# A change to a kernel

A Trainium2 kernel in raw Bass. Each change is traced through the code before it is run; then its result is given, and at the end why.

## The inputs

From the reference program:

~~~python
kernel_name = 'mk_gnn_resnorm_d2_gnn_r32_5c9825'
~~~

The reference program's inputs, by name, type and shape:

~~~text
x: float32 [96, 1024]
src: int32 [3168]
dst: int32 [3168]
edge_type_5: int32 [3168]
L0_gnn_edge_type_weights: float32 [4]
L0_gnn_wq: float32 [1024, 1024]
L0_gnn_bq: float32 [1024]
L0_gnn_wk: float32 [1024, 1024]
L0_gnn_bk: float32 [1024]
L0_gnn_wv: float32 [1024, 1024]
L0_gnn_bv: float32 [1024]
L0_gnn_wiq: float32 [1024, 1024]
L0_gnn_biq: float32 [1024]
L0_gnn_wik: float32 [1024, 1024]
L0_gnn_bik: float32 [1024]
L0_gnn_wiv: float32 [1024, 1024]
L0_gnn_biv: float32 [1024]
L0_gnn_wo: float32 [1024, 1024]
L0_gnn_bo: float32 [1024]
L1_gnn_W: float32 [1024, 1024]
L1_gnn_a: float32 [1, 2048]
~~~

## The kernel

This version passes the check below. Parts that the changes do not touch are left out, as marked.

~~~python
import concourse.bass as bass
from concourse import mybir
from contextlib import ExitStack
def build(nc, x, src, dst, edge_type_5, etw, wq, bq, wk, bk, wv, bv, wiq, biq, wik, bik, wiv, biv, wo, bo,
          gat_w, gat_a, out):
    f32, bf16, i32 = mybir.dt.float32, mybir.dt.bfloat16, mybir.dt.int32
    ALU, ACT, AX = mybir.AluOpType, mybir.ActivationFunctionType, mybir.AxisListType
    N, F = x.shape
    P = 128
    KC = F // P
    HEADS, HD = 16, F // 16
    HALF = F // 2
    SCALE = HD ** -0.5
    EC = 32
    EP = src.shape[0] // EC
    EG = 4
    NEG = -1.0e30
    EPS = 1e-5
    TR = 256
    TPM = F // TR
    NRAW, NWT = 6, 6
    STREAM = [wq, wk, wiq, wik, wv, wiv, wo]
    TILES = TPM * len(STREAM)
# ... lines 24 to 30 stand in the diff
    with ctx:
        def sb(name, shape, dt=f32):
            return ctx.enter_context(nc.sbuf_tensor(name, shape, dt))
        def ps(name):
            return ctx.enter_context(nc.psum_tensor(name, [P, 512], f32))
        def sem(name):
            return ctx.enter_context(nc.semaphore(name))
        raw = sb("raw", [P, NRAW, KC * TR])
        wt = sb("wt", [P, NWT, KC * TR])
        gat_w_sb = sb("gat_w_sb", [P, KC, F])
        x_nodes = sb("x_nodes", [N, F])
# ... lines 42 to 46 left out
        q2T = sb("q2T", [P, KC, N])
        k2T = sb("k2T", [P, KC, N])
        v2 = sb("v2", [N, F])
        probs = sb("probs", [N, HEADS, N])
        probsT = sb("probsT", [N, HEADS, N])
        mixed = sb("mixed", [N, F])
        gat_a_all = sb("gat_a_all", [P, 2, F])
# ... lines 54 to 59 stand in the diff
        ident = sb("ident", [P, P])
        NB = 7
        bias_rows = sb("bias_rows", [NB * KC, P])
        biasT = sb("biasT", [P, NB * KC])
        small = sb("small", [P, 256])
        edge_rows_i = sb("edge_rows_i", [EC, 3, EP], i32)
        edge_rows = sb("edge_rows", [EC, 3, EP])
        edge_rows_b = sb("edge_rows_b", [EC, 2, EP], bf16)
        edge_cols = sb("edge_cols", [EP, 3, EC])
        edge_work = sb("edge_work", [EP, 5, EC])
# ... lines 70 to 73 left out
        chunk_base = sb("chunk_base", [EP, EC])
# ... lines 75 to 80 left out
        countT = sb("countT", [N, N])
        absentT = sb("absentT", [N, N])
        etw_all = sb("etw_all", [N, 4])
        etw_a = sb("etw_a", [N, 4])
        etw_soft = sb("etw_soft", [N, 4])
        gz = sb("gz", [N, 5, N])
# ... lines 87 to 93 left out
        x_band = scratch[0:N, :]
        junk = scratch
        oT = qT
        yT = vT
        x1 = x_nodes
# ... lines 99 to 104 left out
        wide = [ps(f"wide{i}") for i in range(2)]
        misc = [ps(f"misc{i}") for i in range(4)]
        raw_in = [sem(f"raw_in{i}") for i in range(NRAW)]
        x_in, bias_in, edge_in, etw_in = sem("x_in"), sem("bias_in"), sem("edge_in"), sem("etw_in")
        first_in = [sem(f"first_in{j}") for j in range(2)]
        gat_w_in = [sem(f"gat_w_in{g}") for g in range(4)]
        gat_a_in, out_done = sem("gat_a_in"), sem("out_done")
        wt_ready, tile_done = sem("wt_ready"), sem("tile_done")
        acc_read, wide_read = sem("acc_read"), sem("wide_read")
        x_band_ready = sem("x_band_ready")
        ident_ready, xT_psum, xT_ready, bias_psum, bias_ready = (
            sem("ident_ready"), sem("xT_psum"), sem("xT_ready"), sem("bias_psum"), sem("bias_ready"))
        pool_const, edge_conv, edge_psum, edge_cols_ready, keys_placed = (
            sem("pool_const"), sem("edge_conv"), sem("edge_psum"), sem("edge_cols_ready"), sem("keys_placed"))
        keys_psum, keys_compared, kept_ready, hot_ready, val_ready = (
            sem("keys_psum"), sem("keys_compared"), sem("kept_ready"), sem("hot_ready"), sem("val_ready"))
        latest_psum, latest_read, count_psum, count_ready = (
            sem("latest_psum"), sem("latest_read"), sem("count_psum"), sem("count_ready"))
        etw_pre, etw_ln, mask_ready = sem("etw_pre"), sem("etw_ln"), sem("mask_ready")
        scores_psum, masked_ready, probs_ready, probsT_psum, probsT_ready = (
            sem("scores_psum"), sem("masked_ready"), sem("probs_ready"), sem("probsT_psum"),
# ... lines 126 to 145 stand in the diff
            return (head % 2) * 2 + head // 8
        def slot_of(head):
            return (head // 2) % 4
        HEADS_OF = [[hh for hh in range(HEADS) if bank_of(hh) == b] for b in range(4)]
        HEAD_ORDER = [hh for b in range(4) for hh in HEADS_OF[b]]
# ... lines 151 to 154 left out
        def _(sp):
# ... lines 156 to 180 left out
            def load_gat_w(g):
                if g == 0:
                    sp.wait_ge(count_psum, 1)
                    sp.wait_ge(latest_psum, EC // EG)
# ... lines 185 to 188 left out
            sp.dma_start(x_nodes[:, :], x).then_inc(x_in, 16)
# ... lines 190 to 194 left out
            for half in range(2):
                sp.wait_ge(final_ready, half + 1)
                sp.dma_start(out[:, half * HALF:(half + 1) * HALF],
                             final[:, half * HALF:(half + 1) * HALF]).then_inc(out_done, 16)
            sp.wait_ge(out_done, 32)
        @block.gpsimd
        def _(pool):
            links = [0]
            def link(ins):
# ... lines 204 to 211 stand in the diff
            for m, b in enumerate((bq, bk, bv, bo)):
                pool.dma_start(bias_rows[KC * m:KC * m + KC, :].rearrange("k (a d) -> k a d", a=4),
                               b.rearrange("(a k d) -> k a d", a=4, k=KC)).then_inc(bias_in, 16)
            for m, b in enumerate((biq, bik)):
                pool.dma_start(bias_rows[KC * (4 + m):KC * (5 + m), :],
                               b.rearrange("(k p) -> k p", p=P)).then_inc(bias_in, 16)
            for g in range(2):
                pool.dma_start(bias_rows[KC * 6 + 4 * g:KC * 6 + 4 * g + 4, :]
                               .rearrange("k (a d) -> k a d", a=4),
                               biv.rearrange("(g a k d) -> g k a d", g=2, a=4, k=4)[g]
                               ).then_inc(bias_in, 16)
            pool.dma_start(etw_all[:, :], etw.rearrange("(o n) -> o n", o=1).to_broadcast([N, 4])
                           ).then_inc(etw_in, 16)
# ... lines 225 to 230 stand in the diff
                           allow_small_or_imprecise_dtypes=True)
            nc.gpsimd.iota(chunk_base[:, :], pattern=[[4, EC]], base=3, channel_multiplier=0,
                           allow_small_or_imprecise_dtypes=True)
            nc.gpsimd.affine_select(out=later[:, :], in_=later[:, :], compare_op=ALU.is_gt, fill=0.0,
                                    base=0, pattern=[[1, EP]], channel_multiplier=-1)
            nc.gpsimd.affine_select(out=diag3[:, :], in_=diag3[:, :], compare_op=ALU.not_equal, fill=3.0,
                                    base=0, pattern=[[-1, N]], channel_multiplier=1).then_inc(pool_const, 1)
            pool.wait_ge(edge_in, 48)
            nc.gpsimd.tensor_copy(edge_rows[:, :, :], edge_rows_i[:, :, :]).then_inc(edge_conv, 1)
# ... lines 240 to 246 left out
            pool.wait_ge(edge_cols_ready, 1)
            pool.wait_ge(pool_const, 1)
            for k, hot in enumerate((src_hot, dst_hot)):
                link(nc.gpsimd.tensor_tensor(hot, node_ids[:, :].rearrange("p (c n) -> p c n", c=1)
                                        .to_broadcast([EP, EC, N]),
                                        edge_cols[:, k, :].rearrange("p (c n) -> p c n", n=1)
                                        .to_broadcast([EP, EC, N]), ALU.subtract))
                nc.gpsimd.tensor_scalar(hot, hot, 0.0, None, ALU.is_equal).then_inc(hot_ready, 1)
            pool.wait_ge(hot_ready, 2)
            pool.wait_ge(kept_ready, 1)
            nc.gpsimd.tensor_tensor(dst_val, dst_hot,
                                    edge_work[:, 4, :].rearrange("p (c n) -> p c n", n=1)
# ... lines 259 to 267 stand in the diff
                    ins = nc.gpsimd.tensor_tensor(wsum[:, :], first, gat_w_sb[:, k, :], ALU.add)
                    if k < KC - 1:
# ... lines 270 to 275 stand in the diff
            def link(ins):
                links[0] += 1
                ins.then_inc(act_chain, 1)
                act.wait_ge(act_chain, links[0])
            nc.scalar.preload_act_table_set("natural_log_exp_and_others")
            for g in range(2):
# ... lines 282 to 287 stand in the diff
            link(nc.scalar.activation(etw_a[:, :], etw_a[:, :], ACT.Exp))
            nc.scalar.activation(etw_a[:, :], etw_a[:, :], ACT.Ln, bias=1.0).then_inc(etw_ln, 1)
            act.wait_ge(bias_ready, 1)
            dest = {T_WQ: (qT, 0), T_WK: (kT, 1), T_WIQ: (q2T, 4), T_WIK: (k2T, 5), T_WV: (vT, 2)}
            def evacuate(tile, turn):
# ... lines 293 to 295 left out
                for j in range(2):
                    chunk = 4 * j + t if m in BANDED_OUT else 2 * t + j
                    last = nc.scalar.activation(to[:, chunk, :], acc[turn % 2][:, j * N:(j + 1) * N],
                                                ACT.Identity,
                                                bias=biasT[:, KC * brow + chunk:KC * brow + chunk + 1])
                last.then_inc(acc_read, 1)
            def exps(b):
                act.wait_ge(masked_ready, b + 1)
                for hh in HEADS_OF[b]:
                    nc.scalar.activation(probs[:, hh, :], probs[:, hh, :], ACT.Exp,
                                         bias=col(NMAX + 4 * b + slot_of(hh)),
                                         accum_out=col(ROWSUM + hh)).then_inc(probs_ready, 1)
            for tile in range(T_WIV):
                if tile > T_WV:
                    exps(tile - T_WV - 1)
                evacuate(tile, tile)
            exps(3)
            for b in range(4):
# ... lines 314 to 346 stand in the diff
            def link(ins):
                links[0] += 1
                ins.then_inc(dve_chain, 1)
                dve.wait_ge(dve_chain, links[0])
            arrived = [0] * NRAW
            def transpose_tile(tile):
                m, slot, to = matrix_of(tile), tile % NRAW, tile % NWT
                arrived[slot] += 0 if tile == 0 else 128 if m == T_WO else 64
                if arrived[slot]:
                    dve.wait_ge(raw_in[slot], arrived[slot])
                if tile >= NWT:
                    dve.wait_ge(tile_done, tile - NWT + 1)
                for j in range(2):
                    if tile == 0:
                        dve.wait_ge(first_in[j], 64)
                    if m in BANDED_OUT:
                        i = raw[:, slot, :].rearrange("p (A j i) -> p j A i", j=2, i=256)[:, j]
                        o = wt[:, to, :].rearrange("p (k j A b) -> p j A k b", k=KC, j=2, b=32)[:, j]
                    else:
                        i = raw[:, slot, :].rearrange("p (j c i) -> p j c i", j=2, i=256)[:, j]
                        o = wt[:, to, :].rearrange("p (k j c b) -> p j c k b", k=KC, j=2, b=32)[:, j]
                    nc.vector.transpose(o, i).then_inc(wt_ready, 1)
            def compare_keys(g):
                dve.wait_ge(keys_psum, g + 1)
                if g:
                    dve.wait_ge(keys_compared, g)
                for j in range(EG):
                    c = EG * g + j
                    last = nc.vector.scalar_tensor_tensor(
                        out=junk[0:EP, j * EP:(j + 1) * EP], in0=misc[g % 2][0:EP, j * EP:(j + 1) * EP],
                        scalar=edge_work[:, 0, c:c + 1], in1=later[:, :], op0=ALU.is_equal, op1=ALU.mult,
                        accum_out=edge_work[:, 1, c:c + 1])
                last.then_inc(keys_compared, 1)
            def read_latest(g):
                dve.wait_ge(latest_psum, g + 1)
                nc.vector.tensor_reduce(latest_g[:, g, :], misc[2 + g % 2][0:N, 0:EG * N].rearrange(
                    "p (c n) -> p n c", c=EG), AX.X, ALU.max).then_inc(latest_read, 1)
            def build_mask():
                dve.wait_ge(latest_read, EC // EG)
                link(nc.vector.tensor_reduce(latest[:, :], latest_g[:, :, :].rearrange("p g n -> p n g"),
                                             AX.X, ALU.max))
                link(nc.vector.tensor_tensor(latest[:, :], latest[:, :], diag3[:, :], ALU.max))
                link(nc.vector.tensor_copy(latest_i[:, :], latest[:, :]))
                link(nc.vector.tensor_single_scalar(latest_i[:, :], latest_i[:, :], 3, op=ALU.bitwise_and))
                link(nc.vector.tensor_copy(mask_part[:, :], latest_i[:, :]))
                dve.wait_ge(etw_ln, 1)
                nc.vector.scalar_tensor_tensor(out=etw_soft[:, :], in0=etw_all[:, :], scalar=0.0,
                                               in1=etw_a[:, :], op0=ALU.max, op1=ALU.add)
                link(nc.vector.tensor_scalar(mask[:, :], latest[:, :], 2.5, NEG, ALU.is_lt, ALU.mult))
                for w in range(4):
                    link(nc.vector.tensor_scalar(gz[:, 0, :], mask_part[:, :], float(w),
                                                 etw_soft[:, w:w + 1], ALU.is_equal, ALU.mult))
                    ins = nc.vector.tensor_tensor(mask[:, :], mask[:, :], gz[:, 0, :], ALU.add)
                    if w < 3:
                        link(ins)
                    else:
                        ins.then_inc(mask_ready, 1)
            def mask_scores(b):
                dve.wait_ge(scores_psum, b + 1)
                for hh in HEADS_OF[b]:
                    s = slot_of(hh)
                    last = nc.vector.scalar_tensor_tensor(
                        out=probs[:, hh, :], in0=misc[b][0:N, s * N:(s + 1) * N], scalar=SCALE,
                        in1=mask[:, :], op0=ALU.mult, op1=ALU.add)
                link(last)
                heads = probs[:, HEADS_OF[b][0]:HEADS_OF[b][-1] + 1:2, :]
                nc.vector.tensor_reduce(col(NMAX + 4 * b, 4), heads, AX.X, ALU.max, negate=True
                                        ).then_inc(masked_ready, 1)
            def statistics(halves):
                for half in range(2):
                    ins = nc.vector.bn_stats(col(STAT + 6 * half, 6), halves(half))
# ... lines 418 to 491 stand in the diff
                heads = acc[g][0:N, :].rearrange("p (a e f d) -> p e a f d", a=4, e=2, f=2)
                inv = col(ROWINV + 8 * g, 8).rearrange("p (a e f d) -> p e a f d", a=4, e=2, f=1)
                for e in range(2):
                    nc.vector.tensor_tensor(to[:, e], heads[:, e], inv[:, e].to_broadcast([N, 4, 2, 32]),
                                            ALU.mult).then_inc(mixed_ready, 1)
            def evacuate_oT(g):
                dve.wait_ge(oT_psum, g + 1)
                nc.vector.tensor_tensor(
                    oT[:, 4 * g:4 * g + 4, :], misc[g][:, 0:4 * N].rearrange("p (c n) -> p c n", c=4),
                    biasT[:, 6 * KC + 4 * g:6 * KC + 4 * g + 4].rearrange("p (c n) -> p c n", n=1)
                    .to_broadcast([P, 4, N]), ALU.add).then_inc(oT_ready, 1)
            def residual_1(b):
                dve.wait_ge(tile_done, T_WO + 2 * b + 2)
                for i in range(4):
                    chunk = 4 * (i % 2) + 2 * b + i // 2
                    nc.vector.scalar_tensor_tensor(
# ... lines 508 to 519 stand in the diff
            dve.wait_ge(y_psum, 2)
            statistics(lambda half: wide[half][0:N, :])
            nc.vector.tensor_scalar(col(NEGM), col(AGG), -1.0, None, ALU.mult).then_inc(neg_mean_ready, 1)
            dve.wait_ge(dots_psum, 1)
            link(nc.vector.tensor_copy(logit_parts[:, :], misc[0][0:N, 0:4]))
# ... lines 525 to 538 stand in the diff
            link(nc.vector.scalar_tensor_tensor(out=gz[:, 3, :], in0=gz[:, 0, :], scalar=0.1,
# ... lines 540 to 545 stand in the diff
            link(nc.vector.tensor_scalar(col(INV + 1), misc[3][0:N, 0:1], EPS, None, ALU.add))
            nc.vector.reciprocal(col(INV), col(INV + 1)).then_inc(inv_ready, 1)
# ... lines 548 to 563 stand in the diff
                                        ALU.mult).then_inc(final_ready, 1)
        @block.tensor
        def _(pe):
            pe.wait_ge(ident_ready, 1)
            pe.wait_ge(x_band_ready, 1)
            for k in range(KC):
                last = nc.tensor.transpose(misc[k // 4][:, (k % 4) * N:(k % 4 + 1) * N], x_band[:, k * P:(k + 1) * P],
# ... lines 571 to 580 stand in the diff
                                               ident[0:EC, 0:EC])
                last.then_inc(edge_psum, 1)
            def column_products(tile, rhs):
                turn = tile
                m, slot = matrix_of(tile), tile % NWT
                if turn >= 2:
                    pe.wait_ge(acc_read, turn - 1)
                for j in range(2):
                    pe.wait_ge(wt_ready, 2 * tile + j + 1)
                    for k in range(KC):
                        last = nc.tensor.matmul(acc[turn % 2][:, j * N:(j + 1) * N],
                                                wt[:, slot, k * TR + j * P:k * TR + (j + 1) * P],
                                                rhs[:, k, :], start=(k == 0), stop=(k == KC - 1))
                last.then_inc(tile_done, 1)
            def row_products(tile, lhsT):
                slot, t = tile % NWT, tile % TPM
                pe.wait_ge(wt_ready, 2 * tile + 2)
                for k in range(KC):
                    last = nc.tensor.matmul(wide[t // 2][0:N, (t % 2) * TR:(t % 2 + 1) * TR],
                                            lhsT[:, k, :], wt[:, slot, k * TR:(k + 1) * TR],
                                            start=(k == 0), stop=(k == KC - 1))
                last.then_inc(tile_done, 1)
            def spread_keys(g):
                if g >= 2:
                    pe.wait_ge(keys_compared, g - 1)
                span = slice(g * EG * EP, (g + 1) * EG * EP)
                nc.tensor.matmul(misc[g % 2][0:EP, 0:EG * EP], times_n[:, :], key_src[:, span],
                                 start=True, stop=False)
                nc.tensor.matmul(misc[g % 2][0:EP, 0:EG * EP], times_1[:, :], key_dst[:, span],
                                 start=False, stop=True).then_inc(keys_psum, 1)
            def latest_edges(g):
                if g >= 2:
                    pe.wait_ge(latest_read, g - 1)
                for j in range(EG):
                    last = nc.tensor.matmul(misc[2 + g % 2][0:N, j * N:(j + 1) * N], src_hot[:, EG * g + j, :],
                                            dst_val[:, EG * g + j, :], start=True, stop=True)
                last.then_inc(latest_psum, 1)
            sources = {T_WQ: xT, T_WK: xT, T_WIQ: qT, T_WIK: kT, T_WV: xT}
            pe.wait_ge(xT_ready, 2)
            for tile in range(T_WIV):
                if tile == T_WIQ:
                    pe.wait_ge(acc_read, T_WK)
                if tile == T_WIK:
# ... lines 624 to 636 stand in the diff
                if 10 <= tile < 14:
                    latest_edges(2 * (tile - 10))
                    latest_edges(2 * (tile - 10) + 1)
                if tile == T_WV - 2:
                    for c in range(EC):
                        last = nc.tensor.matmul(wide[0][0:N, 0:N], dst_hot[:, c, :], src_hot[:, c, :],
                                                start=(c == 0), stop=(c == EC - 1))
                    last.then_inc(count_psum, 1)
                if tile == T_WV:
                    pe.wait_ge(acc_read, T_WV)
                    pe.wait_ge(keys_compared, EC // EG)
                    pe.wait_ge(latest_read, EC // EG)
                    for b in range(4):
                        for hh in HEADS_OF[b]:
                            rows = slice(HD * (hh % 2), HD * (hh % 2) + HD)
                            last = nc.tensor.matmul(misc[b][0:N, slot_of(hh) * N:(slot_of(hh) + 1) * N],
# ... lines 653 to 665 stand in the diff
                pe.wait_ge(wide_read, g + 1)
                for hh in range(8 * g, 8 * g + 8):
                    last = nc.tensor.matmul(acc[g][0:N, (hh % 8) * HD:(hh % 8 + 1) * HD],
                                            probsT[:, 4 * bank_of(hh) + slot_of(hh), :],
                                            v2[:, hh * HD:(hh + 1) * HD], start=True, stop=True)
                last.then_inc(mix_psum, 1)
            def transpose_mixed(g):
                pe.wait_ge(mixed_ready, 2 * g + 2)
                for k in range(4):
                    last = nc.tensor.transpose(misc[g][:, k * N:(k + 1) * N],
                                               mixed[:, (4 * g + k) * P:(4 * g + k + 1) * P],
                                               ident[0:N, 0:N])
                last.then_inc(oT_psum, 1)
            def project(t, g):
# ... lines 680 to 682 left out
                for j in range(2):
                    i = 2 * (t % 2) + j
                    for k in range(4 * g, 4 * g + 4):
                        at = k * TR + j * P
                        last = nc.tensor.matmul(misc[2 + t // 2][:, i * N:(i + 1) * N],
                                                wt[:, tile % NWT, at:at + P], oT[:, k, :],
                                                start=(i == 0 and k == 0), stop=(k == KC - 1),
                                                skip_group_check=True)
# ... lines 691 to 696 stand in the diff
            mix_heads(0)
            row_products(T_WIV + 3, vT)
            transpose_mixed(0)
# ... lines 700 to 709 left out
            def graph_products(half, ks, start=False):
                for k in ks:
                    nc.tensor.matmul(acc[half][0:N, :], yT[:, k, :],
                                     gat_w_sb[:, k, half * HALF:(half + 1) * HALF],
                                     start=(start and k == ks[0]), stop=False)
            def subtract_mean(half):
                nc.tensor.matmul(acc[half][0:N, :], mean_rows[:, :], wsum[:, half * HALF:(half + 1) * HALF],
                                 start=False, stop=True).then_inc(h_psum, 1)
            for g in range(4):
                pe.wait_ge(gat_w_in[g], 64)
            pe.wait_ge(yT_ready, 4)
            graph_products(0, (0, 4, 1, 5), start=True)
            pe.wait_ge(yT_ready, 8)
            for k in range(KC):
                last = nc.tensor.transpose(wide[k // 4][0:N, (k % 4) * P:(k % 4 + 1) * P], yT[:, k, :],
                                           ident[:, :])
                if k % 4 == 3:
                    last.then_inc(y_psum, 1)
            graph_products(0, (2, 6, 3, 7))
            pe.wait_ge(wa_sum_ready, 1)
            nc.tensor.matmul(misc[0][0:N, 2:4], ones[:, :], wa_sum[:, :], start=True, stop=True)
            for k in range(KC):
# ... lines 732 to 758 stand in the diff
def kernel(**inputs):
    import numpy as _np
    import concourse.bacc as _bacc
# ... lines 762 to 773 left out
~~~

## The check

Each version is built for the chip and then run in the instruction-level simulator with its race detector on. The run must end, and the outputs must be finite and agree with the reference within bounds. A version can fail by a data race, a semaphore race, a deadlock, NaN or inf, wrong values, a read of memory that it has not written, or a refusal by the build. The simulator fills memory that was never written with NaN and refuses most reads of bytes that still belong to an earlier tile.

## Change 1, to the kernel above

~~~diff
--- before.py
+++ after.py
@@ -24,7 +24,7 @@
     T_WQ, T_WK, T_WIQ, T_WIK, T_WV, T_WIV, T_WO = [TPM * m for m in range(7)]
     BANDED_OUT = (T_WQ, T_WK, T_WV, T_WO)
     GAT_W_AFTER = (T_WIV + 1, T_WIV + 3, T_WO + 1, T_WO + 3)
-    DOTS_AFTER = (T_WIV + 3, T_WO + 1, T_WO + 3)
+    DOTS_AFTER = (T_WIV + 2, T_WO, T_WO + 2)
     def matrix_of(tile):
         return tile - tile % TPM
     ctx = ExitStack()
@@ -54,6 +54,7 @@
         wsum = sb("wsum", [P, F])
         wa = sb("wa", [P, 2, KC])
         wa_sum = sb("wa_sum", [P, 2])
+        wa_prod = sb("wa_prod", [P, F])
         ones = sb("ones", [P, N])
         mean_rows = sb("mean_rows", [P, N])
         logit_parts = sb("logit_parts", [N, 4])
@@ -126,20 +127,20 @@
             sem("probsT_ready"))
         mix_psum, mixed_ready, oT_psum, oT_ready = (
             sem("mix_psum"), sem("mixed_ready"), sem("oT_psum"), sem("oT_ready"))
-        yT_ready, y_psum, var_ready, rstd_guess, x1_ready = (
-            sem("yT_ready"), sem("y_psum"), sem("var_ready"), sem("rstd_guess"),
-            sem("x1_ready"))
+        yT_ready, y_psum, var_ready, x1_ready = (
+            sem("yT_ready"), sem("y_psum"), sem("var_ready"), sem("x1_ready"))
         wsum_ready, wa_ready, wa_sum_ready, neg_mean_ready, mean_psum, mean_rows_ready, rstd_ready = (
             sem("wsum_ready"), sem("wa_ready"), sem("wa_sum_ready"), sem("neg_mean_ready"),
             sem("mean_psum"), sem("mean_rows_ready"), sem("rstd_ready"))
         h_psum, h_ready, dots_psum, logits_ready, spread_psum, gexp_in, gexp_out, adj_ready = (
             sem("h_psum"), sem("h_ready"), sem("dots_psum"), sem("logits_ready"), sem("spread_psum"),
             sem("gexp_in"), sem("gexp_out"), sem("adj_ready"))
+        wa_prod_ready, wa1_ready, pow_ready = sem("wa_prod_ready"), sem("wa1_ready"), sem("pow_ready")
         agg_psum, degree_psum = sem("agg_psum"), sem("degree_psum")
         inv_ready, elu_done, final_ready = sem("inv_ready"), sem("elu_done"), sem("final_ready")
         pool_chain, dve_chain, act_chain = sem("pool_chain"), sem("dve_chain"), sem("act_chain")
-        STAT, AGG, VEPS, LNV, GUESS, SQ, RSTD, NEGM = 0, 12, 14, 15, 16, 17, 18, 19
-        ROWSUM, ROWINV, NMAX, DOTS, AL, INV, ONE = 32, 48, 64, 80, 84, 86, 90
+        STAT, AGG, VEPS, RSTD, NEGM, MHALF = 0, 12, 14, 18, 19, 20
+        ROWSUM, ROWINV, NMAX, DOTS, AL, INV = 32, 48, 64, 80, 84, 86
         def col(c, w=1, p=N):
             return small[0:p, c:c + w]
         def bank_of(head):
@@ -204,8 +205,6 @@
                 links[0] += 1
                 ins.then_inc(pool_chain, 1)
                 pool.wait_ge(pool_chain, links[0])
-            for k, e in enumerate((src, dst, edge_type_5)):
-                pool.dma_start(edge_rows_i[:, k, :], e.rearrange("(c e) -> c e", c=EC)).then_inc(edge_in, 16)
             link(nc.gpsimd.memset(ident[:, :], 0.0))
             nc.gpsimd.affine_select(out=ident[:, :], in_=ident[:, :], compare_op=ALU.not_equal, fill=1.0,
                                     base=0, pattern=[[-1, P]], channel_multiplier=1).then_inc(ident_ready, 1)
@@ -225,6 +224,7 @@
             link(nc.gpsimd.memset(later[:, :], 1.0))
             link(nc.gpsimd.memset(diag3[:, :], 0.0))
             nc.gpsimd.memset(ones[:, :], 1.0)
+            nc.gpsimd.memset(small[:, MHALF:MHALF + 1], -0.5)
             nc.gpsimd.memset(times_n[:, :], float(N))
             nc.gpsimd.memset(times_1[:, :], 1.0)
             nc.gpsimd.iota(node_ids[:, :], pattern=[[1, N]], base=0, channel_multiplier=0,
@@ -259,9 +259,14 @@
                                     .to_broadcast([EP, EC, N]), ALU.mult).then_inc(val_ready, 1)
             pool.dma_start(gat_a_all[:, :, :].rearrange("p a n -> p (a n)"), gat_a.to_broadcast([P, 2 * F])
                            ).then_inc(gat_a_in, 16)
+            pool.wait_ge(gat_a_in, 16)
             for g in range(4):
                 pool.wait_ge(gat_w_in[g], 64)
                 for k in (2 * g, 2 * g + 1):
+                    if k:
+                        pool.wait_ge(wa1_ready, k)
+                    nc.gpsimd.tensor_tensor(wa_prod[:, :], gat_w_sb[:, k, :], gat_a_all[:, 1, :], ALU.mult
+                                            ).then_inc(wa_prod_ready, 1)
                     if k == 0:
                         continue
                     first = gat_w_sb[:, 0, :] if k == 1 else wsum[:, :]
@@ -270,6 +275,9 @@
                         link(ins)
                     else:
                         ins.then_inc(wsum_ready, 1)
+            for turn in range(2):
+                pool.wait_ge(var_ready, turn + 1)
+                nc.gpsimd.tensor_tensor(col(RSTD), col(VEPS), col(MHALF), ALU.pow).then_inc(rstd_ready, 1)
         @block.scalar
         def _(act):
             links = [0]
@@ -282,6 +290,8 @@
                 act.wait_ge(xT_psum, g + 1)
                 nc.scalar.activation(xT[:, 4 * g:4 * g + 4, :], misc[g][:, 0:4 * N].rearrange(
                     "p (c n) -> p c n", c=4), ACT.Copy).then_inc(xT_ready, 1)
+            for k, e in enumerate((src, dst, edge_type_5)):
+                act.dma_start(edge_rows_i[:, k, :], e.rearrange("(c e) -> c e", c=EC)).then_inc(edge_in, 16)
             act.wait_ge(bias_psum, 1)
             nc.scalar.activation(biasT[:, :], misc[2][:, 0:NB * KC], ACT.Copy).then_inc(bias_ready, 1)
             act.wait_ge(etw_pre, 1)
@@ -314,33 +324,40 @@
                 act.wait_ge(probsT_psum, b + 1)
                 nc.scalar.activation(probsT[:, 4 * b:4 * b + 4, :], quarter(misc[b], N), ACT.Copy
                                      ).then_inc(probsT_ready, 1)
+            def add_up(k):
+                act.wait_ge(wa_prod_ready, k + 1)
+                nc.scalar.activation(wa_prod[:, :], wa_prod[:, :], ACT.Copy, accum_out=wa[:, 1, k:k + 1]
+                                     ).then_inc(wa1_ready, 1)
+            add_up(0)
+            add_up(1)
             for half in range(2):
                 act.wait_ge(tile_done, T_WIV + 2 * half + 2)
                 nc.scalar.activation(v2[:, half * HALF:(half + 1) * HALF], wide[half][0:N, :], ACT.Copy
                                      ).then_inc(wide_read, 1)
-            act.wait_ge(var_ready, 1)
-            link(nc.scalar.activation(col(LNV), col(VEPS), ACT.Ln))
-            nc.scalar.activation(col(GUESS), col(LNV), ACT.Exp, scale=-0.5).then_inc(rstd_guess, 1)
+                add_up(2 + half)
+            for k in range(4, KC):
+                add_up(k)
             act.wait_ge(mean_psum, 1)
             nc.scalar.activation(mean_rows[:, :], misc[1][:, 0:N], ACT.Copy).then_inc(mean_rows_ready, 1)
-            act.wait_ge(gexp_in, 1)
-            nc.scalar.activation(gz[:, 2, :], gz[:, 1, :], ACT.Exp).then_inc(gexp_out, 1)
             act.wait_ge(rstd_ready, 1)
-            for half in range(2):
+            def evacuate_h(half):
                 act.wait_ge(h_psum, half + 1)
                 nc.scalar.activation(h[:, half * HALF:(half + 1) * HALF], acc[half][0:N, :], ACT.Copy,
                                      scale=col(RSTD)).then_inc(h_ready, 1)
-            act.wait_ge(inv_ready, 1)
-            for half in range(2):
+            def elu_parts(half):
                 act.wait_ge(agg_psum, half + 1)
                 span = slice(half * HALF, (half + 1) * HALF)
                 nc.scalar.activation(elu_e[:, span], wide[half][0:N, :], ACT.Exp, scale=col(INV)
                                      ).then_inc(elu_done, 1)
                 nc.scalar.activation(elu_r[:, span], wide[half][0:N, :], ACT.Relu, scale=col(INV)
                                      ).then_inc(elu_done, 1)
-            act.wait_ge(var_ready, 2)
-            link(nc.scalar.activation(col(LNV), col(VEPS), ACT.Ln))
-            nc.scalar.activation(col(GUESS), col(LNV), ACT.Exp, scale=-0.5).then_inc(rstd_guess, 1)
+            act.wait_ge(gexp_in, 1)
+            nc.scalar.activation(gz[:, 2, :], gz[:, 1, :], ACT.Exp).then_inc(gexp_out, 1)
+            evacuate_h(0)
+            act.wait_ge(inv_ready, 1)
+            elu_parts(0)
+            evacuate_h(1)
+            elu_parts(1)
         @block.vector
         def _(dve):
             links = [0]
@@ -418,74 +435,14 @@
                 link(ins)
                 link(nc.vector.bn_aggr(col(AGG, 2), small[0:N, STAT:STAT + 12]))
                 nc.vector.tensor_scalar(col(VEPS), col(AGG + 1), EPS, None, ALU.add).then_inc(var_ready, 1)
-            def finish_rstd(turn):
-                dve.wait_ge(rstd_guess, turn + 1)
-                link(nc.vector.scalar_tensor_tensor(out=col(SQ), in0=col(GUESS), scalar=col(GUESS),
-                                                    in1=col(VEPS), op0=ALU.mult, op1=ALU.mult))
-                link(nc.vector.tensor_scalar(col(SQ), col(SQ), -0.5, 1.5, ALU.mult, ALU.add))
-                nc.vector.tensor_tensor(col(RSTD), col(SQ), col(GUESS), ALU.mult).then_inc(rstd_ready, 1)
-                dve.wait_ge(rstd_ready, turn + 1)
-            dve.wait_ge(x_in, 16)
-            nc.vector.tensor_copy(x_band[:, :].rearrange("p (k a d) -> p a k d", k=KC, a=4),
-                                  x_nodes[:, :].rearrange("p (a k d) -> p a k d", k=KC, a=4)
-                                  ).then_inc(x_band_ready, 1)
-            transpose_tile(0)
-            dve.wait_ge(etw_in, 16)
-            nc.vector.scalar_tensor_tensor(out=etw_a[:, :], in0=etw_all[:, :], scalar=-1.0,
-                                           in1=etw_all[:, :], op0=ALU.mult, op1=ALU.min).then_inc(etw_pre, 1)
-            dve.wait_ge(edge_psum, 1)
-            nc.vector.tensor_copy(edge_cols[:, :, :], misc[3][0:EP, 0:3 * EC].rearrange(
-                "p (k c) -> p k c", k=3)).then_inc(edge_cols_ready, 1)
-            dve.wait_ge(edge_cols_ready, 1)
-            dve.wait_ge(pool_const, 1)
-            nc.vector.scalar_tensor_tensor(out=edge_work[:, 0, :], in0=edge_cols[:, 0, :], scalar=float(N),
-                                           in1=edge_cols[:, 1, :], op0=ALU.mult, op1=ALU.add)
-            link(nc.vector.tensor_scalar(edge_work[:, 2, :], edge_cols[:, 2, :], 0.0, 4.0, ALU.is_equal,
-                                         ALU.mult))
-            link(nc.vector.tensor_tensor(edge_work[:, 2, :], edge_work[:, 2, :], edge_cols[:, 2, :], ALU.add))
-            link(nc.vector.tensor_tensor(edge_work[:, 3, :], edge_work[:, 2, :], chunk_base[:, :], ALU.add))
             def products_with_a(g):
                 dve.wait_ge(gat_w_in[g], 64)
                 for k in (2 * g, 2 * g + 1):
-                    for side in range(2):
-                        if products[0]:
-                            dve.wait_ge(wa_ready, products[0])
-                        nc.vector.scalar_tensor_tensor(
-                            out=junk[:, :], in0=gat_w_sb[:, k, :], scalar=1.0, in1=gat_a_all[:, side, :],
-                            op0=ALU.mult, op1=ALU.mult, accum_out=wa[:, side, k:k + 1]
-                            ).then_inc(wa_ready, 1)
-                        products[0] += 1
-            products = [0]
-            for tile in range(1, TILES):
-                transpose_tile(tile)
-                if tile in DOTS_AFTER:
-                    if tile == DOTS_AFTER[0]:
-                        dve.wait_ge(gat_a_in, 16)
-                    products_with_a(DOTS_AFTER.index(tile))
-                if tile == 3:
-                    dve.wait_ge(xT_ready, 2)
-                if 4 <= tile < 8:
-                    compare_keys(2 * (tile - 4))
-                    compare_keys(2 * (tile - 4) + 1)
-                if tile == 7:
-                    dve.wait_ge(keys_compared, EC // EG)
-                    nc.vector.scalar_tensor_tensor(out=edge_work[:, 4, :], in0=edge_work[:, 1, :],
-                                                   scalar=0.5, in1=edge_work[:, 3, :], op0=ALU.is_lt,
-                                                   op1=ALU.mult).then_inc(kept_ready, 1)
-                if 12 <= tile < 16:
-                    read_latest(2 * (tile - 12))
-                    read_latest(2 * (tile - 12) + 1)
-                if tile == 16:
-                    dve.wait_ge(count_psum, 1)
-                    nc.vector.tensor_copy(countT[:, :], wide[0][0:N, 0:N]).then_inc(count_ready, 1)
-                    dve.wait_ge(count_ready, 1)
-                    nc.vector.tensor_scalar(absentT[:, :], countT[:, :], 0.5, NEG, ALU.is_lt, ALU.mult)
-                    build_mask()
-                    dve.wait_ge(mask_ready, 1)
-                if 19 <= tile < 23:
-                    mask_scores(tile - 19)
-            dve.wait_ge(probs_ready, HEADS)
-            link(nc.vector.reciprocal(col(ROWINV, HEADS), col(ROWSUM, HEADS)))
+                    if k:
+                        dve.wait_ge(wa_ready, k)
+                    nc.vector.scalar_tensor_tensor(
+                        out=junk[:, :], in0=gat_w_sb[:, k, :], scalar=1.0, in1=gat_a_all[:, 0, :],
+                        op0=ALU.mult, op1=ALU.mult, accum_out=wa[:, 0, k:k + 1]).then_inc(wa_ready, 1)
             def divide_mix(g):
                 dve.wait_ge(mix_psum, g + 1)
                 to = mixed[:, g * HALF:(g + 1) * HALF].rearrange("p (e f a d) -> p e a f d", e=2, f=2, a=4)
@@ -508,12 +465,61 @@
                         out=yT[:, chunk, :], in0=misc[2 + b][:, i * N:(i + 1) * N],
                         scalar=biasT[:, 3 * KC + chunk:3 * KC + chunk + 1], in1=xT[:, chunk, :],
                         op0=ALU.add, op1=ALU.add).then_inc(yT_ready, 1)
-            divide_mix(0)
-            evacuate_oT(0)
+            def edge_columns():
+                dve.wait_ge(etw_in, 16)
+                nc.vector.scalar_tensor_tensor(out=etw_a[:, :], in0=etw_all[:, :], scalar=-1.0,
+                                               in1=etw_all[:, :], op0=ALU.mult, op1=ALU.min).then_inc(etw_pre, 1)
+                dve.wait_ge(edge_psum, 1)
+                nc.vector.tensor_copy(edge_cols[:, :, :], misc[3][0:EP, 0:3 * EC].rearrange(
+                    "p (k c) -> p k c", k=3)).then_inc(edge_cols_ready, 1)
+                dve.wait_ge(edge_cols_ready, 1)
+                dve.wait_ge(pool_const, 1)
+                nc.vector.scalar_tensor_tensor(out=edge_work[:, 0, :], in0=edge_cols[:, 0, :], scalar=float(N),
+                                               in1=edge_cols[:, 1, :], op0=ALU.mult, op1=ALU.add)
+                link(nc.vector.tensor_scalar(edge_work[:, 2, :], edge_cols[:, 2, :], 0.0, 4.0, ALU.is_equal,
+                                             ALU.mult))
+                link(nc.vector.tensor_tensor(edge_work[:, 2, :], edge_work[:, 2, :], edge_cols[:, 2, :], ALU.add))
+                link(nc.vector.tensor_tensor(edge_work[:, 3, :], edge_work[:, 2, :], chunk_base[:, :], ALU.add))
+            for tile in range(1, TILES):
+                transpose_tile(tile)
+                if tile == T_WO + 1:
+                    dve.wait_ge(probs_ready, HEADS)
+                    link(nc.vector.reciprocal(col(ROWINV, HEADS), col(ROWSUM, HEADS)))
+                    divide_mix(0)
+                    evacuate_oT(0)
+                if tile in DOTS_AFTER:
+                    if tile == DOTS_AFTER[0]:
+                        dve.wait_ge(gat_a_in, 16)
+                    products_with_a(DOTS_AFTER.index(tile))
+                if tile == 2:
+                    edge_columns()
+                    dve.wait_ge(xT_ready, 2)
+                if 5 <= tile < 9:
+                    compare_keys(2 * (tile - 5))
+                    compare_keys(2 * (tile - 5) + 1)
+                if tile == 8:
+                    dve.wait_ge(keys_compared, EC // EG)
+                    nc.vector.scalar_tensor_tensor(out=edge_work[:, 4, :], in0=edge_work[:, 1, :],
+                                                   scalar=0.5, in1=edge_work[:, 3, :], op0=ALU.is_lt,
+                                                   op1=ALU.mult).then_inc(kept_ready, 1)
+                if 12 <= tile < 16:
+                    read_latest(2 * (tile - 12))
+                    read_latest(2 * (tile - 12) + 1)
+                if tile == 16:
+                    dve.wait_ge(count_psum, 1)
+                    nc.vector.tensor_copy(countT[:, :], wide[0][0:N, 0:N]).then_inc(count_ready, 1)
+                    dve.wait_ge(count_ready, 1)
+                    nc.vector.tensor_scalar(absentT[:, :], countT[:, :], 0.5, NEG, ALU.is_lt, ALU.mult)
+                    build_mask()
+                    dve.wait_ge(mask_ready, 1)
+                if tile == T_WV + 3:
+                    for b in range(4):
+                        mask_scores(b)
             divide_mix(1)
             evacuate_oT(1)
             products_with_a(3)
-            dve.wait_ge(wa_ready, 2 * KC)
+            dve.wait_ge(wa_ready, KC)
+            dve.wait_ge(wa1_ready, KC)
             nc.vector.tensor_reduce(wa_sum[:, :], wa[:, :, :], AX.X, ALU.add).then_inc(wa_sum_ready, 1)
             residual_1(0)
             residual_1(1)
@@ -525,14 +531,9 @@
             dve.wait_ge(neg_mean_ready, 1)
             link(nc.vector.scalar_tensor_tensor(out=col(DOTS, 2), in0=logit_parts[:, 2:4], scalar=col(NEGM),
                                                 in1=logit_parts[:, 0:2], op0=ALU.mult, op1=ALU.add))
-            finish_rstd(0)
+            dve.wait_ge(rstd_ready, 1)
             nc.vector.tensor_scalar(col(AL, 2), col(DOTS, 2), col(RSTD), None, ALU.mult
                                     ).then_inc(logits_ready, 1)
-            for half in range(2):
-                nc.vector.tensor_scalar(
-                    x1[:, :].rearrange("p (a k d) -> p k a d", a=4, k=KC)[:, 4 * half:4 * half + 4],
-                    wide[half][0:N, :].rearrange("p (k a d) -> p k a d", k=4, a=4),
-                    col(AGG), col(RSTD), ALU.subtract, ALU.mult).then_inc(x1_ready, 1)
             dve.wait_ge(logits_ready, 1)
             dve.wait_ge(spread_psum, 1)
             link(nc.vector.tensor_scalar(gz[:, 0, :], misc[2][0:N, 0:N], col(AL + 1), None, ALU.add))
@@ -540,6 +541,11 @@
                                                 in1=gz[:, 0, :], op0=ALU.mult, op1=ALU.max))
             nc.vector.scalar_tensor_tensor(out=gz[:, 1, :], in0=gz[:, 3, :], scalar=-1.0, in1=absentT[:, :],
                                            op0=ALU.mult, op1=ALU.add).then_inc(gexp_in, 1)
+            for half in range(2):
+                nc.vector.tensor_scalar(
+                    x1[:, :].rearrange("p (a k d) -> p k a d", a=4, k=KC)[:, 4 * half:4 * half + 4],
+                    wide[half][0:N, :].rearrange("p (k a d) -> p k a d", k=4, a=4),
+                    col(AGG), col(RSTD), ALU.subtract, ALU.mult).then_inc(x1_ready, 1)
             dve.wait_ge(gexp_out, 1)
             nc.vector.tensor_tensor(gz[:, 4, :], gz[:, 2, :], countT[:, :], ALU.mult).then_inc(adj_ready, 1)
             dve.wait_ge(degree_psum, 1)
@@ -548,16 +554,17 @@
             def y2_half(half):
                 return y2[:, half * HALF:(half + 1) * HALF]
             def residual_2(half):
-                dve.wait_ge(elu_done, 2 * half + 2)
+                dve.wait_ge(elu_done, 2 * half + 1)
                 span = slice(half * HALF, (half + 1) * HALF)
                 link(nc.vector.scalar_tensor_tensor(out=y2_half(half), in0=elu_e[:, span], scalar=1.0,
                                                     in1=x1[:, span], op0=ALU.min, op1=ALU.add))
+                dve.wait_ge(elu_done, 2 * half + 2)
                 link(nc.vector.scalar_tensor_tensor(out=y2_half(half), in0=elu_r[:, span], scalar=-1.0,
                                                     in1=y2_half(half), op0=ALU.add, op1=ALU.add))
                 return y2_half(half)
             dve.wait_ge(x1_ready, 2)
             statistics(residual_2)
-            finish_rstd(1)
+            dve.wait_ge(rstd_ready, 2)
             for half in range(2):
                 span = slice(half * HALF, (half + 1) * HALF)
                 nc.vector.tensor_scalar(final[:, span], y2_half(half), col(AGG), col(RSTD), ALU.subtract,
@@ -571,10 +578,11 @@
                                            ident[0:N, 0:N])
                 if k % 4 == 3:
                     last.then_inc(xT_psum, 1)
-            def small_transposes():
+            def transpose_biases():
                 pe.wait_ge(bias_in, 16 * 8)
                 nc.tensor.transpose(misc[2][:, 0:NB * KC], bias_rows[:, :], ident[0:NB * KC, 0:NB * KC]
                                     ).then_inc(bias_psum, 1)
+            def transpose_edges():
                 pe.wait_ge(edge_conv, 1)
                 for k in range(3):
                     last = nc.tensor.transpose(misc[3][0:EP, k * EC:(k + 1) * EC], edge_rows[:, k, :],
@@ -624,13 +632,15 @@
                     pe.wait_ge(acc_read, T_WIQ)
                 column_products(tile, sources[matrix_of(tile)])
                 if tile == 0:
-                    small_transposes()
-                if tile == 2:
+                    transpose_biases()
+                if tile == 1:
+                    transpose_edges()
+                if tile == 3:
                     pe.wait_ge(keys_placed, 2)
                     pe.wait_ge(pool_const, 1)
-                if 2 <= tile < 6:
-                    spread_keys(2 * (tile - 2))
-                    spread_keys(2 * (tile - 2) + 1)
+                if 3 <= tile < 7:
+                    spread_keys(2 * (tile - 3))
+                    spread_keys(2 * (tile - 3) + 1)
                 if tile == 10:
                     pe.wait_ge(val_ready, 1)
                     pe.wait_ge(hot_ready, 2)
@@ -653,13 +663,6 @@
                                                     q2T[rows, hh // 2, :], k2T[rows, hh // 2, :],
                                                     start=True, stop=True)
                         last.then_inc(scores_psum, 1)
-            pe.wait_ge(masked_ready, 4)
-            for b in range(4):
-                for hh in HEADS_OF[b]:
-                    pe.wait_ge(probs_ready, HEAD_ORDER.index(hh) + 1)
-                    last = nc.tensor.transpose(misc[b][0:N, slot_of(hh) * N:(slot_of(hh) + 1) * N],
-                                               probs[:, hh, :], ident[0:N, 0:N])
-                last.then_inc(probsT_psum, 1)
             pe.wait_ge(acc_read, T_WIV)
             pe.wait_ge(count_ready, 1)
             def mix_heads(g):
@@ -691,6 +694,13 @@
                 if g == 1:
                     last.then_inc(tile_done, 1)
             row_products(T_WIV, vT)
+            pe.wait_ge(masked_ready, 4)
+            for b in range(4):
+                for hh in HEADS_OF[b]:
+                    pe.wait_ge(probs_ready, HEAD_ORDER.index(hh) + 1)
+                    last = nc.tensor.transpose(misc[b][0:N, slot_of(hh) * N:(slot_of(hh) + 1) * N],
+                                               probs[:, hh, :], ident[0:N, 0:N])
+                last.then_inc(probsT_psum, 1)
             row_products(T_WIV + 1, vT)
             row_products(T_WIV + 2, vT)
             pe.wait_ge(probsT_ready, 4)
@@ -732,27 +742,29 @@
                 last = nc.tensor.matmul(misc[0][0:N, 0:2], yT[:, k, :],
                                         wa[:, :, k], start=(k == 0), stop=(k == KC - 1))
             last.then_inc(dots_psum, 1)
-            graph_products(1, (0, 1), start=True)
             pe.wait_ge(neg_mean_ready, 1)
             nc.tensor.matmul(misc[1][:, 0:N], col(NEGM).to_broadcast([N, P]), ident[0:N, 0:N],
                              start=True, stop=True).then_inc(mean_psum, 1)
-            graph_products(1, (2, 3))
+            graph_products(1, (0, 1), start=True)
             pe.wait_ge(logits_ready, 1)
             nc.tensor.matmul(misc[2][0:N, 0:N], col(AL).to_broadcast([N, N]), ident[0:N, 0:N],
                              start=True, stop=True).then_inc(spread_psum, 1)
             pe.wait_ge(mean_rows_ready, 1)
             pe.wait_ge(wsum_ready, 1)
             subtract_mean(0)
-            graph_products(1, (4, 5, 6, 7))
-            subtract_mean(1)
+            graph_products(1, (2, 3, 4))
+            def aggregate(half):
+                pe.wait_ge(h_ready, half + 1)
+                nc.tensor.matmul(wide[half][0:N, :], gz[:, 4, :], h[:, half * HALF:(half + 1) * HALF],
+                                 start=True, stop=True).then_inc(agg_psum, 1)
             pe.wait_ge(adj_ready, 1)
             nc.tensor.matmul(misc[3][0:N, 0:1], gz[:, 4, :], ones[0:N, 0:1], start=True, stop=True
                              ).then_inc(degree_psum, 1)
             pe.wait_ge(x1_ready, 2)
-            for half in range(2):
-                pe.wait_ge(h_ready, half + 1)
-                nc.tensor.matmul(wide[half][0:N, :], gz[:, 4, :], h[:, half * HALF:(half + 1) * HALF],
-                                 start=True, stop=True).then_inc(agg_psum, 1)
+            aggregate(0)
+            graph_products(1, (5, 6, 7))
+            subtract_mean(1)
+            aggregate(1)
 _INS = ['x', 'src', 'dst', 'edge_type_5', 'L0_gnn_edge_type_weights', 'L0_gnn_wq', 'L0_gnn_bq', 'L0_gnn_wk',
         'L0_gnn_bk', 'L0_gnn_wv', 'L0_gnn_bv', 'L0_gnn_wiq', 'L0_gnn_biq', 'L0_gnn_wik', 'L0_gnn_bik',
         'L0_gnn_wiv', 'L0_gnn_biv', 'L0_gnn_wo', 'L0_gnn_bo', 'L1_gnn_W', 'L1_gnn_a']
~~~

### Trace

1. Hunks in order.
 - DOTS_AFTER moves from (T_WIV + 3, T_WO + 1, T_WO + 3) to (T_WIV + 2, T_WO, T_WO + 2).
 - New SBUF buffer wa_prod [P, F] f32.
 - Semaphore rstd_guess goes; wa_prod_ready, wa1_ready and pow_ready come. Columns LNV, GUESS, SQ and ONE of small go; MHALF = 20 comes.
 - Pool: the three edge DMAs leave; a memset of small[:, 20:21]; a wait on gat_a_in; eight products into wa_prod; two pow instructions into col(RSTD).
 - Scalar: edge DMAs after the xT evacuations; add_up(k) into wa[:, 1, k]; Ln/Exp for rstd removed; h and elu evacuations interleaved.
 - Vector: 74 old lines become 14: finish_rstd, the x_band copy, transpose_tile(0), the edge columns, the tile loop and the row reciprocal go; products_with_a handles side 0 only.
 - Vector, next hunk: edge_columns() and a new tile loop; divide_mix(0) and evacuate_oT(0) inside it; wa waits become KC each.
 - Vector tail: rstd waits, x1 moved after gexp_in, residual_2 waits split.
 - Tensor: small_transposes split in two, spread_keys one tile later, probs transposes after row_products(T_WIV), graph products reordered, aggregate(half).

2. Sizes. bias_rows splits bq, bk, bv and bo as "(a k d) -> k a d" with a=4, k=KC and 128 columns, so d = 32, and with KC = F // P the value KC = 8 gives F = 1024. TPM = 4, TILES = 28, T_WV = 16, T_WIV = 20, T_WO = 24. DOTS_AFTER is (22, 24, 26). wa_prod takes 4096 bytes per partition; the total cannot be formed from the printed lines, as scratch and others are left out.

3. Pool pow: `nc.gpsimd.tensor_tensor(col(RSTD), col(VEPS), col(MHALF), ALU.pow)`. Are the operands reachable? All three are columns of small in SBUF, so the rule that GpSimd cannot touch PSUM is kept. MHALF is written by the Pool memset over 128 partitions, and `pool.wait_ge(pool_const, 1)`, met by a later Pool instruction than that memset, stands before the pow. Whether pow is accepted for this form the Trainium skill does not say. VEPS is ordered by `pool.wait_ge(var_ready, turn + 1)`, incremented in statistics.

4. wa_prod handshake. Pool for k = 0 writes and increments wa_prod_ready to 1; add_up(0) waits 1, sums in place, wa1_ready = 1. For k = 1 Pool waits wa1_ready ≥ 1; for k = 7 it waits 7. add_up(7) waits 8. The counts agree, and vector waits wa1_ready ≥ KC = 8 before wa_sum. The Scalar and Pool streams alternate with no overlapping access.

5. Side 0: products_with_a waits wa_ready ≥ k for k ≥ 1, one increment per k, 8 in all, and `dve.wait_ge(wa_ready, KC)` matches. Calls: index 0 at tile 22, 1 at 24, 2 at 26, and 3 after the loop. g covers 0 to 3.

6. Now the removed block of the vector engine, line by line against its return. finish_rstd: replaced by Pool pow. The etw_a instruction, the edge_cols copy and the edge_work instructions: all back inside edge_columns(). The reciprocal of ROWSUM: back at tile == T_WO + 1 = 25. The compare, latest, count and mask blocks: back in the new loop. What remains are these removed lines:
 `dve.wait_ge(x_in, 16)`,
 `nc.vector.tensor_copy(x_band[:, :]...).then_inc(x_band_ready, 1)`,
 `transpose_tile(0)`.
 Do they return anywhere? edge_columns() opens with `dve.wait_ge(etw_in, 16)` and contains neither. The new loop is `for tile in range(1, TILES): transpose_tile(tile)`, starting at 1. The lines after it begin with divide_mix(1).

7. Could they sit in text that the diff does not print? The old hunk covers lines 418 to 491 and the new one 14 lines from 435; the following unchanged text is divide_mix, evacuate_oT and the head of residual_1, and the next hunk's new start 465 equals 508 + 17 − 60. So no added line is hidden between. Unchanged lines left out elsewhere lie mostly in the allocations and the SP, Pool, Scalar and PE streams; none of the printed ones increments x_band_ready, whose one visible producer is the removed copy.

8. Who waits? The tensor stream starts with
 `pe.wait_ge(ident_ready, 1)`
 `pe.wait_ge(x_band_ready, 1)`.
 ident_ready reaches 1 from the Pool affine_select. x_band_ready stays at 0. PE never passes its second line, so the first transpose never issues and xT_psum stays 0.

9. Propagation. Scalar waits xT_psum ≥ 1 before its first evacuation and stops; the edge DMAs, now placed behind that, never start. Pool waits edge_in ≥ 48 and stops. Vector runs transpose_tile(1), then transpose_tile(2), as far as their raw loads arrive; at tile 2 edge_columns() waits edge_psum ≥ 1, which PE would give after transpose_edges. It stops there. SP ends its stream with waits on final_ready, which only the vector tail raises. Every engine is stuck.

10. A second count, independent of that. column_products(0) waits wt_ready ≥ 1 and 2, and tile t waits 2t + 2. With tile 0 never transposed, wt_ready after tile 1 is 2, so even if x_band_ready were raised, PE at tile 0 would pass on tile 1's increments and read wt slot 0 that has not been written. At most 2 × 27 = 54 increments come, while tile 27 would want 56 by the same pattern. That fault lies behind the first stop and is not reached.

11. Does any other fault come earlier, among instructions that do run? Those are the Pool constants up to the edge_in wait, the bias and etw DMAs, the SP loads, two vector transposes and the etw_a instruction. transpose_tile(1) adds 64 to arrived[1] and waits raw_in[1]; tile 2 likewise with slot 2, and wt slots 1 and 2 differ. The etw_a instruction waits etw_in ≥ 16, where the single DMA gives 16. The new memset at column 20 meets no other writer of small in this span. No race is visible there.

12. The tail in brief. x1 now follows gexp_in, and PE still waits `pe.wait_ge(x1_ready, 2)` before aggregate overwrites wide. Aggregate(0) waits h_ready ≥ 1, and acc[1] still collects graph products meanwhile: a separate tensor. These places hold but are unreachable.

13. Weighing. The missing x_band copy leaves x_band_ready with no visible increment, certain on every schedule, and it stops PE before any arithmetic; the missing tile 0 comes later. A refusal by the build over pow or space is only possible. The forecast is a hang: tensor waits for x_band_ready, and the other engines wait behind tensor.

Verdict before the run: it deadlocks (chance of passing: 2 in 100).

### Result

The version deadlocked.

~~~text
DeadlockException: Deadlock detected!
simulate(): machine quiescent with 28 timeline(s) still parked — deadlock:
  core 0 I-261: parked on SemWait { wait: SyncWait { sync_type: semaphore, id: 108, ant_name: Some("edge_in"), wait_mode: sem_ge_imm, wait_value: Some(48), wait_reg: None }, receive_overhead_ns: 35 }
  core 0 I-319: parked on SemWait { wait: SyncWait { sync_type: semaphore, id: 124, ant_name: Some("xT_psum"), wait_mode: sem_ge_imm, wait_value: Some(1), wait_reg: None }, receive_overhead_ns: 8 }
  core 0 I-467: parked on SemWait { wait: SyncWait { sync_type: semaphore, id: 130, ant_name: Some("edge_psum"), wait_mode: sem_ge_imm, wait_value: Some(1), wait_reg: None }, receive_overhead_ns: 7 }
  core 0 I-806: parked on SemWait { wait: SyncWait { sync_type: semaphore, id: 122, ant_name: Some("x_band_ready"), wait_mode: sem_ge_imm, wait_value: Some(1), wait_reg: None }, receive_overhead_ns: 29 }
[cut]
~~~

## Trying a fix

Steps 6, 8 and 9 find this fault, and step 10 its twin. I-806 waits for `x_band_ready` ≥ 1; `xT_psum`, `edge_in` and `edge_psum` are the waits behind it. The repair restores the copy and `transpose_tile(0)` before the loop, keeping `edge_columns()` at tile 2. The message is cut.

~~~diff
--- before.py
+++ after.py
@@ -481,4 +481,9 @@
                 link(nc.vector.tensor_tensor(edge_work[:, 2, :], edge_work[:, 2, :], edge_cols[:, 2, :], ALU.add))
                 link(nc.vector.tensor_tensor(edge_work[:, 3, :], edge_work[:, 2, :], chunk_base[:, :], ALU.add))
+            dve.wait_ge(x_in, 16)
+            nc.vector.tensor_copy(x_band[:, :].rearrange("p (k a d) -> p a k d", k=KC, a=4),
+                                  x_nodes[:, :].rearrange("p (a k d) -> p a k d", k=KC, a=4)
+                                  ).then_inc(x_band_ready, 1)
+            transpose_tile(0)
             for tile in range(1, TILES):
                 transpose_tile(tile)
~~~

The copy raises `x_band_ready` to 1, and tile 0 brings `wt_ready` to 2 × 28 = 56. The `xT_ready` wait at tile 2 still precedes the first write of `junk`, which shares scratch with `x_band`. Later counts agree, and no wait cycle appears in the printed order. The risks are faults hidden so far: the Pool `pow`, the space for `wa_prod`, and left-out aliases around the reordered tail. A pass is likely. Chance of passing: 83 in 100.

The patched version passed the check.

The run confirms that the restored statements clear the deadlock and that the reordered tail, `ALU.pow` on Pool and the space for `wa_prod` pass the check; the patched version was not run on a chip. The patch cures the fault and adds no wait that the kernel before the change lacked. It gives up no part of the change: `edge_columns()` stays at tile 2. `transpose_tile(0)` was not tested apart from the copy.

## Why change 1 failed

The rule comes from the code and the message: a wait whose only increment is deleted is never met. Before the change the vector stream opened with the wait on `x_in`, the copy with its increment and `transpose_tile(0)`, all ahead of any wait on data that the tensor engine produces. The change removed all three and kept `pe.wait_ge(x_band_ready, 1)`. A chip would be expected to hang too: the Trainium skill, in "Debugging Trainium Hangs", names unsatisfiable semaphore waits as a cause of hangs.

The trace in hindsight. The forecast was right. Steps 6 to 8 decided it, by listing the removed vector lines against their return and finding the tensor wait that still needs one of them. Steps 8 and 9 predicted the four waits that the message prints.

Step 10's second fault, the missing `transpose_tile(0)`, was not reached in the failing run; the patched version restores that call as well. Its counts hold: 27 tiles give 54 increments, and the twenty-eighth brings 56.

Step 11 counts "two vector transposes"; each `transpose_tile` call issues two, so tiles 1 and 2 issue four, which does not change the verdict. In step 12 "a separate tensor" rests on the left-out definition of `acc`, and step 8 on streams partly left out; the deadlock settles the latter. The patched version ran to its end, so the simulator accepts the `ALU.pow` form that step 3 left open; the chip stays open.

To carry over. When a change moves or deletes lines, tick each removed line or call that increments a semaphore against the added lines, and look for the waits on any engine that still need it.
